# A change to a kernel

A Trainium2 kernel in raw Bass. Each change is traced through the code before it is run; then its result is given, and at the end why.

## The inputs

From the reference program:

~~~python
kernel_name = 'mk_recurrent_d1_jaxref_r8_073b31'
_drawn_inputs = setup_inputs
def setup_inputs(seed: int=0):
    np.random.seed(seed)
    _w = jnp.asarray
    def _L0_attn_setup():
        import jax, jax.numpy as jnp
        import numpy as np
        D_MODEL = 256
        NHEAD = 16
        LN_EPS = 1e-05
        key = jax.random.key(seed)
        ks = jax.random.split(key, 6)
        scale = 1.0 / np.sqrt(D_MODEL)
        return {'x': jax.random.normal(ks[0], (4, 512, D_MODEL), dtype=jnp.float32), 'Wq': jax.random.normal(ks[1], (D_MODEL, D_MODEL), dtype=jnp.float32) * scale, 'Wv': jax.random.normal(ks[2], (D_MODEL, D_MODEL), dtype=jnp.float32) * scale, 'Wg': jax.random.normal(ks[3], (D_MODEL, D_MODEL), dtype=jnp.float32) * scale, 'Wo': jax.random.normal(ks[4], (D_MODEL, D_MODEL), dtype=jnp.float32) * scale, 'beta': jnp.full((NHEAD,), -0.2, dtype=jnp.float32), 'ln_g': jnp.ones((D_MODEL,), dtype=jnp.float32), 'ln_b': jnp.zeros((D_MODEL,), dtype=jnp.float32)}
    _L0_attn_in = _L0_attn_setup()
    def _L0_ffn_setup():
        import jax, jax.numpy as jnp
        import numpy as np
        NUM_EXPERTS = 8
        TOP_K = 2
        key = jax.random.key(seed)
        ks = jax.random.split(key, 5)
        B, L, D, H = (2, 256, 256, 512)
        return {'layer_input': jax.random.normal(ks[0], (B, L, D), jnp.float32), 'router_weight': jax.random.normal(ks[1], (NUM_EXPERTS, D), jnp.float32) * 0.02, 'w_in': jax.random.normal(ks[2], (NUM_EXPERTS, 2 * H, D), jnp.float32) * 0.02, 'w_out': jax.random.normal(ks[3], (NUM_EXPERTS, D, H), jnp.float32) * 0.02, 'bias': jax.random.normal(ks[4], (D,), jnp.float32) * 0.02}
    _L0_ffn_in = _L0_ffn_setup()
    _d = {'L0_attn_x': _L0_attn_in['x'], 'L0_attn_Wq': _L0_attn_in['Wq'], 'L0_attn_Wv': _L0_attn_in['Wv'], 'L0_attn_Wg': _L0_attn_in['Wg'], 'L0_attn_Wo': _L0_attn_in['Wo'], 'L0_attn_beta': _L0_attn_in['beta'], 'L0_attn_ln_g': _L0_attn_in['ln_g'], 'L0_attn_ln_b': _L0_attn_in['ln_b'], 'L0_ffn_router_weight': _L0_ffn_in['router_weight'], 'L0_ffn_w_in': _L0_ffn_in['w_in'], 'L0_ffn_w_out': _L0_ffn_in['w_out'], 'L0_ffn_bias': _L0_ffn_in['bias']}
    _x0 = _d['L0_attn_x']
    _d['L0_attn_x'] = jax.random.normal(jax.random.fold_in(jax.random.key(seed), 1), (8, 512, 256), dtype=_x0.dtype)
    del _x0
    return _d
def setup_inputs(seed=0):
    import zlib
    import numpy as np
    out = dict(_drawn_inputs(seed))
    spreads = {'L0_attn_beta': (-0.20000000298023224, 0.6),
     'L0_attn_ln_g': (1.0, 0.6),
     'L0_attn_ln_b': (0.0, 0.8)}
    factors = {'L0_attn_Wq': 6.976,
     'L0_attn_Wv': 6.883,
     'L0_attn_Wg': 7.312,
     'L0_attn_Wo': 6.877,
     'L0_ffn_router_weight': 8.0,
     'L0_ffn_w_in': 8.0,
     'L0_ffn_w_out': 8.0,
     'L0_ffn_bias': 37.82}
    for name, (base, spread) in spreads.items():
        noise = np.random.default_rng([zlib.crc32(name.encode()), seed]).standard_normal(out[name].shape)
        drawn = base * np.exp(spread * noise) if base else spread * noise
        out[name] = jnp.asarray(drawn.astype(out[name].dtype))
    for name, factor in factors.items():
        out[name] = (out[name] * factor).astype(out[name].dtype)
    return out
~~~

## The kernel

This version passes the check below. Parts that the changes do not touch are left out, as marked.

~~~python
from contextlib import ExitStack
import numpy as np
import concourse.bass as bass
from concourse import mybir
F32, F16, I32 = mybir.dt.float32, mybir.dt.float16, mybir.dt.int32
ALU, ACT, AX = mybir.AluOpType, mybir.ActivationFunctionType, mybir.AxisListType
P = 128
B, S, D = 8, 512, 256
T = B * S
NT = T // P
KD = D // P
TPC = S // P
CH = B
NH = 16
E, HID, TOPK = 8, 512, 2
KH = HID // P
BLOCK = 256
SB = BLOCK // P
PAIRS = TOPK * T // BLOCK
SINGLES = E - 1
BLOCKS = PAIRS + SINGLES
UNIT_ROWS = P
LIST = PAIRS + E
REGION = T + BLOCK
SLOTS = E * REGION + BLOCK
META = 4
ROW = D + META
# ... lines 28 to 34 left out
GROUPS = 2
GT = NT // GROUPS
GC = CH // GROUPS
# ... lines 38 to 41 left out
N_SCATTERS = TOPK * NT
# ... lines 43 to 49 left out
def units(b):
    return SB if not isinstance(b, int) or b < PAIRS else 1
# ... lines 52 to 54 left out
    return sum(units(a) for a in range(i, b, 2))
# ... lines 56 to 58 left out
    return sum(units(a) for a in range(1 - i, b, 2))
def build(nc, x, wq, wv, wg, wo, beta, ln_g, ln_b, router, w_exp, bias, out):
    ctx = ExitStack()
    with ctx:
        def sb(name, shape, dt=F32):
            return ctx.enter_context(nc.sbuf_tensor(name, shape, dt))
        def sem(name):
            return ctx.enter_context(nc.semaphore(name))
        slots_dram = nc.dram_tensor("slots_dram", (SLOTS, ROW), F32).ap()
        y_dram = nc.dram_tensor("y_dram", (ROWS_OUT, D), F32).ap()
        w_raw = sb("w_raw", [P, E * EW])
        w_hi = w_raw[:, 0:E * EW // 2].bitcast(F16)
        w_lo = w_raw[:, E * EW // 2:E * EW].bitcast(F16)
# ... lines 72 to 77 stand in the diff
        WORK = 5 * KD * S + STAGES * PIECE
        work = sb("work", [P, WORK])
        at = [0]
        def part(raw, words):
            at[0] += words
            return raw[:, at[0] - words:at[0]]
        def recurrence_buffers(raw):
            n = KD * S
            return (part(raw, n).rearrange("p (m n) -> p m n", m=KD),
                    part(raw, n).rearrange("p (m n) -> p m n", m=KD),
                    part(raw, n // 2).bitcast(F16).rearrange("p (m n) -> p m n", m=KD),
                    part(raw, n // 2).bitcast(F16).rearrange("p (m n) -> p m n", m=KD))
        z = part(work, KD * S).rearrange("p (j d) -> p j d", d=D)
        gate = part(work, KD * S).rearrange("p (m n) -> p m n", m=KD)
        x_early = work[:, at[0]:WORK].rearrange("p (t d) -> p t d", d=D)
        early_buffers = recurrence_buffers(work)
        wst = part(work, STAGES * PIECE).rearrange("p (s n) -> p s n", s=STAGES)
# ... lines 95 to 101 stand in the diff
        g32 = [part(rows_raw, 2 * BLOCK).rearrange("p (m n) -> p m n", m=2) for _ in range(2)]
        g_hi = [part(rows_raw, KH * BLOCK // 2).bitcast(F16).rearrange("p (m n) -> p m n", m=KH)
                for _ in range(2)]
        g_lo = [part(rows_raw, KH * BLOCK // 2).bitcast(F16).rearrange("p (m n) -> p m n", m=KH)
                for _ in range(2)]
        ys = [part(rows_raw, SB * D).rearrange("p (s d) -> p s d", d=D) for _ in range(2)]
        is_first, gate_c, dest_f = [[part(rows_raw, SB) for _ in range(2)] for _ in range(3)]
        dest = [part(rows_raw, SB).bitcast(I32) for _ in range(2)]
        one_in = part(rows_raw, SINGLES * META).rearrange("p (n r) -> p n r", r=META)
# ... lines 111 to 135 left out
        blk_s, blk_row_f, blk_e8, pair_row, pair_e, is_pair = [routing((LIST,), "b") for _ in range(6)]
# ... lines 137 to 152 left out
        ident32 = sb("ident32", [P, P])
# ... lines 154 to 162 left out
        blk_off = sb("blk_off", [1, BLOCKS], I32)
        blk_row = sb("blk_row", [1, BLOCKS], I32)
        pos_i = [sb(f"pos_i{c}", [P, NT], I32) for c in range(TOPK)]
        bankA, bankB, bankC, bankD = [
            ctx.enter_context(nc.psum_tensor(f"bank{n}", [P, 2, 512], F32)) for n in "ABCD"]
        AB = [bankA, bankB]
# ... lines 169 to 182 stand in the diff
        wst_loaded = [sem(f"wst_loaded{i}") for i in range(STAGES)]
        consts, pool_step = sem("consts"), sem("pool_step")
        rt_hi, rt_split = sem("rt_hi"), sem("rt_split")
# ... lines 186 to 192 stand in the diff
        blocks_ready, rows_scattered, pads_filled = map(
            sem, ("blocks_ready", "rows_scattered", "pads_filled"))
        v_ps, q_ps, g_ps, yt_ps, zt_ps, o_ps = map(
            sem, ("v_ps", "q_ps", "g_ps", "yt_ps", "zt_ps", "o_ps"))
        states_ready, prod_ready, ybn_done, yaggr_done, y_var, y_rstd, z_ready = map(
            sem, ("states_ready", "prod_ready", "ybn_done", "yaggr_done", "y_var", "y_rstd", "z_ready"))
        w_ready, gate_ready, p_ready, p_hi_ready, p_lo_ready, s_ready = map(
            sem, ("w_ready", "gate_ready", "p_ready", "p_hi_ready", "p_lo_ready", "s_ready"))
# ... lines 201 to 208 stand in the diff
            sem, ("one_h_ps", "one_sil", "one_g", "one_gt_ps", "one_g_hi", "one_split"))
        meta_ready, one_meta_loaded, one_meta_ready, dest_ready = map(
            sem, ("meta_ready", "one_meta_loaded", "one_meta_ready", "dest_ready"))
        y_scattered = [sem(f"y_scattered{i}") for i in range(2)]
        y_loaded = [sem(f"y_loaded{c}") for c in range(CH)]
        moe_silu, gated, dve_added = map(sem, ("moe_silu", "gated", "dve_added"))
        stored = sem("stored")
        x_v = x.rearrange("(t p) d -> p t d", p=P)
# ... lines 217 to 222 stand in the diff
        def _(sp):
            def load_x(g):
                for i in range(2):
                    if not isinstance(g, int) or g >= 2:
                        sp.wait_ge(x_loaded[i], g * 8)
                    sp.dma_start(xst[:, bass.ds(g * TPC + i * TPC, TPC), :],
                                 x_v[:, bass.ds(g * TPC + i * TPC, TPC), :]).then_inc(x_loaded[i], 16)
            repeat(sp, 2, CH, 2, load_x)
            def load_w(c):
                for i in range(PIECES):
                    if not isinstance(c, int) or c * PIECES + i >= STAGES:
                        sp.wait_ge(w_lo_ready, c * PIECES + (i + 1 - STAGES))
# ... lines 235 to 240 stand in the diff
            sp.dma_start(y_v[:, NT, :], bias).then_inc(y_started, 16)
            for c in range(1, 3):
                load_w(c)
            with sp.Fori(3, W_CHUNKS) as c:
                load_w(c)
            sp.wait_ge(blocks_ready, 1)
            no_tokens = fill32[:, :].unsqueeze(1).to_broadcast([P, SB, ROW])
            sp.dma_start(slots_v[:, E * REGION // P:, :], no_tokens).then_inc(pads_filled, 16)
            for e in range(E):
                row = sp.value_load(pad_row[0:1, e:e + 1], min_val=0, max_val=SLOTS - BLOCK)
                sp.dma_start(slots_dram[bass.ds(row, BLOCK), :].rearrange("(s p) r -> p s r", p=P),
                             no_tokens).then_inc(pads_filled, 16)
# ... lines 253 to 265 stand in the diff
                for c in range(b - 2, min(b, X_EARLY)) if isinstance(b, int) and b >= 2 else ():
                    if c == 0:
                        sp.wait_ge(w_lo_ready, W_CHUNKS * PIECES)
                        sp.wait_ge(o_ps, CH)
                    tiles = slice(c * TPC, (c + 1) * TPC)
                    sp.dma_start(x_early[:, tiles, :], x_v[:, tiles, :]).then_inc(x_early_loaded, 16)
# ... lines 272 to 279 stand in the diff
                load_slots(b, b % 2)
            sp.wait_ge(y_ps, BLOCKS)
            sp.dma_start(x_late, x_v[:, X_EARLY * TPC:, :]).then_inc(x_late_loaded, 16)
            for i in range(2):
                sp.wait_ge(y_scattered[i], 16 * scatters_before(BLOCKS, i))
            for c in range(CH):
                sp.dma_start(res[c], y_v[:, c * TPC:(c + 1) * TPC, :]).then_inc(y_loaded[c], 16)
            for c in range(CH):
                sp.wait_ge(dve_added, c + 1)
                sp.dma_start(out_v[:, c * TPC:(c + 1) * TPC, :], res[c]).then_inc(stored, 16)
            sp.wait_ge(stored, 16 * CH)
        @block.gpsimd
        def _(pool):
# ... lines 293 to 311 left out
            def rstd(i, var_ready, count, out_ready):
# ... lines 313 to 317 left out
                pool.tensor_tensor(stat[i][:, 2, :], stat[i][:, 2, :], stat[i][:, 1, :],
                                   ALU.mult).then_inc(out_ready, 1)
# ... lines 320 to 337 left out
            for g in range(AHEAD - 1, CH):
                if g >= AHEAD:
                    pool.wait_ge(x_norm, g + 1 - AHEAD)
                rstd(g % AHEAD, x_var, g + 1, x_rstd)
            scatters = [(pos_i[k][:, t:t + 1], rows[:, t, :]) for t in range(NT) for k in range(TOPK)]
            def scatter(first, end):
                for a in range(first, end):
                    slot, row = scatters[a]
                    if a % (TOPK * GT) == 0:
                        pool.wait_ge(routed, a // (TOPK * GT) + 1)
                    pool.indirect_dma_start(
                        out=slots_dram, out_offset=bass.IndirectOffsetOnAxis(slot, 0),
                        in_=row, in_offset=None,
                        bounds_check=SLOTS - 1, oob_is_err=False).then_inc(rows_scattered, 16)
            done = SCATTERS_FIRST
            scatter(0, done)
            for c in range(CH):
                if c >= 1:
                    pool.wait_ge(z_ready, c)
                rstd(0, y_var, c + 1, y_rstd)
                end = min(done + SCATTERS_EACH, N_SCATTERS)
                scatter(done, end)
# ... lines 360 to 381 stand in the diff
                pool.tensor_tensor(one_first, one_in[:, :, 0], blk_e[:, PAIRS:BLOCKS], ALU.subtract)\
                    .then_inc(pool_step, 1)
                pool.wait_ge(pool_step, before + 1)
                pool.tensor_scalar(one_first, one_first, 0.0, None, ALU.is_equal).then_inc(pool_step, 1)
                pool.wait_ge(pool_step, before + 2)
                pool.tensor_tensor(one_gate, one_in[:, :, 1], one_first, ALU.mult).then_inc(pool_step, 1)
                pool.wait_ge(pool_step, before + 3)
                pool.tensor_tensor(one_gate, one_gate, one_in[:, :, 2], ALU.add)
                pool.tensor_copy(one_dest, one_in[:, :, 3]).then_inc(one_meta_ready, 1)
            def scatter_y(b, i, first=False):
                ones = isinstance(b, int) and b >= PAIRS
                pool.wait_ge(y_sb, b + 1)
                if first:
                    pool.wait_ge(y_started, 16 * (NT // (2 * TPC) + 1))
                else:
                    pool.wait_ge(y_scattered[1 - i], 16 * scatters_other(b, i))
                if not ones:
                    pool.wait_ge(meta_ready, b + 1)
# ... lines 400 to 402 left out
                    pool.tensor_copy(dest[i][:, :], dest_f[i][:, :]).then_inc(dest_ready, 1)
# ... lines 404 to 411 left out
            pool.wait_ge(rows_scattered, 16 * N_SCATTERS)
# ... lines 413 to 426 left out
        def _(act):
# ... lines 428 to 436 left out
            act.activation(rt[:, :, 0, :], rt_st[:, :, :], ACT.Copy, scale=WSCALE).then_inc(rt_hi, 1)
            def norm_x(g):
# ... lines 439 to 468 stand in the diff
                act.wait_ge(zt_ps, c)
                if not isinstance(c, int) or c >= 2:
                    act.wait_ge(p_lo_ready, KD * (c - 1))
                for m in range(KD):
                    act.activation(w[:, m, :], bankD[:, m, :], ACT.Identity, bias=cols[:, 2, m:m + 1],
                                   scale=cols[:, 1, m:m + 1]).then_inc(w_ready, 1)
            def split_p(c, buffers=early_buffers):
                _, w, p_hi, _ = buffers
                if not isinstance(c, int) or c >= 2:
                    act.wait_ge(o_ps, c - 1)
                for m in range(KD):
                    act.wait_ge(p_ready, KD * (c - 1) + m + 1)
                    act.activation(p_hi[:, m, :], w[:, m, :], ACT.Copy).then_inc(p_hi_ready, 1)
            def convert_w(c, i):
                act.wait_ge(wst_loaded[i % STAGES], c * (PIECES // STAGES * 16) + (i // STAGES * 16 + 16))
                act.activation(w_hi[:, bass.ds((c * PIECES + i) * PIECE, PIECE)], wst[:, i % STAGES, :],
                               ACT.Copy, scale=WSCALE).then_inc(w_hi_ready, 1)
            def keep_s(c):
                act.wait_ge(o_ps, c)
# ... lines 488 to 494 stand in the diff
                    split_p(c)
                act.wait_ge(g_ps, c + 1)
                if later:
                    act.wait_ge(p_ready, KD * c)
# ... lines 499 to 508 stand in the diff
                for j in range(TPC):
                    last = act.activation(z[:, j, :], bankD[:, j // 2, j % 2 * D:j % 2 * D + D],
                                          ACT.Identity, bias=stat[0][:, 2, j:j + 1],
                                          scale=stat[0][:, 1, j:j + 1])
# ... lines 513 to 527 stand in the diff
                if before >= 1:
                    act.wait_ge(g_ready, b * 2 - 1 + j)
                act.activation(sil[j][:, :, 0:n], AB[j][:, :, 0:n], ACT.Silu,
                               scale=1.0 / WSCALE).then_inc(sil_ready, 1)
                act.wait_ge(g_ready, b * 2 + j + 1)
                if before >= 2:
# ... lines 534 to 554 stand in the diff
                halves(b + 1, 1, 2)
            for b in range(PAIRS - 2, PAIRS):
                halves(b, b % 2, 2)
            for n in range(SINGLES):
                b, i = PAIRS + n, (PAIRS + n) % 2
                act.wait_ge(one_h_ps, n + 1)
                if n < 2:
                    act.wait_ge(g_ready, 2 * PAIRS - 1 + n)
# ... lines 563 to 570 stand in the diff
            for c in range(CH):
                act.wait_ge(y_loaded[c], 16)
                act.activation(res[c], res[c], ACT.Silu).then_inc(moe_silu, 1)
        @block.vector
        def _(dve):
# ... lines 576 to 580 left out
            def stats_x(g):
# ... lines 582 to 585 left out
                for j in range(TPC):
                    last = dve.bn_stats(bn[i][:, j, :], xst[:, g * TPC + j, :])
                last.then_inc(bn_done, 1)
                dve.wait_ge(bn_done, g + 1)
                if g >= AHEAD:
                    dve.wait_ge(x_rstd, g + 1 - AHEAD)
# ... lines 592 to 601 stand in the diff
            dve.scalar_tensor_tensor(rt[:, :, 1, :], rt_st[:, :, :], WSCALE, rt[:, :, 0, :],
                                     ALU.mult, ALU.subtract).then_inc(rt_split, 1)
# ... lines 604 to 606 left out
            dve.tensor_scalar(cols[:, 3, :], cols[:, 3, :], 0.5, 0.5, ALU.mult, ALU.add)\
               .then_inc(lam_ready, 1)
            def choose(g):
                tiles = slice(g * GT, (g + 1) * GT)
# ... lines 611 to 614 left out
                dve.wait_ge(logits_done, (g + 1) * GC)
# ... lines 616 to 626 left out
                dve.tensor_tensor(chosen[:, g, :, :].rearrange("p e t -> p t e"), oh[0][:, tiles, :],
                                  oh[1][:, tiles, :], ALU.add).then_inc(chosen_ready, 1)
# ... lines 629 to 637 left out
            def place(g):
                tiles = slice(g * GT, (g + 1) * GT)
# ... lines 640 to 651 left out
                dve.tensor_scalar(rows[:, tiles, D + 1], th[:, tiles], 1.0 / WSCALE, None, ALU.mult)
                dve.tensor_scalar(rows[:, tiles, D + 2], th[:, tiles], -0.5 / WSCALE, 0.5 / WSCALE,
                                  ALU.mult, ALU.add).then_inc(routed, 1)
                if g == 0:
                    step(dve.tensor_tensor(base[:, :], region[:, :], run[:, 0, :, GT - 1], ALU.add))
# ... lines 657 to 663 stand in the diff
                    dve.scalar_tensor_tensor(wat_lo[:, :, :, :], wat_st, WSCALE, wat_hi[:, :, :, :],
                                             ALU.mult, ALU.subtract).then_inc(wat_lo_ready, 1)
                if g == GC + 1:
# ... lines 667 to 683 left out
            def list_blocks():
# ... lines 685 to 711 left out
                step(dve.scalar_tensor_tensor(blk_row_f[:, :], n_pair[:, 0:1].to_broadcast([P, LIST]), 2.0,
                                              blk_s[:, :], ALU.mult, ALU.add))
                dve.tensor_tensor(pair_row[:, :], pair_row[:, :], blk_row_f[:, :], ALU.subtract)
                step(dve.tensor_tensor(pair_e[:, :], pair_e[:, :], blk_e8[:, :], ALU.subtract))
                dve.tensor_tensor(pair_row[:, :], pair_row[:, :], is_pair[:, :], ALU.mult)
# ... lines 717 to 724 stand in the diff
                dve.tensor_tensor(pad_row[:, :], region[0:1, :], n_e[0:1, :], ALU.add)\
                   .then_inc(blocks_ready, 1)
            dve.wait_ge(lam_ready, 1)
            def recur(c, convert=True):
                states, _, _, _ = early_buffers
                later = not isinstance(c, int) or c >= 1
# ... lines 731 to 740 left out
                for i in range(PIECES if convert else 0):
                    dve.wait_ge(w_hi_ready, (c - 1) * PIECES + (i + 1))
                    piece = bass.ds(((c - 1) * PIECES + i) * PIECE, PIECE)
                    dve.scalar_tensor_tensor(w_lo[:, piece], wst[:, i % STAGES, :], WSCALE, w_hi[:, piece],
                                             ALU.mult, ALU.subtract).then_inc(w_lo_ready, 1)
                dve.wait_ge(q_ps, c + 1)
                dve.wait_ge(states_ready, c + 1)
                dve.scalar_tensor_tensor(states, bankB[:, :, :], 1.0 / WSCALE ** 2, states,
                                         ALU.mult, ALU.mult).then_inc(prod_ready, 1)
# ... lines 750 to 770 left out
                dve.wait_ge(z_ready, c) if later else dve.wait_ge(x_norm, CH)
# ... lines 772 to 775 left out
            def times_gate(c):
                _, w, _, _ = early_buffers
                for m in range(KD):
                    dve.wait_ge(w_ready, KD * (c - 1) + m + 1)
                    if m == 0:
                        dve.wait_ge(gate_ready, c)
                    dve.tensor_tensor(w[:, m, :], w[:, m, :], gate[:, m, :], ALU.mult).then_inc(p_ready, 1)
            def low_p(c):
                _, w, p_hi, p_lo = early_buffers
                for m in range(KD):
                    dve.wait_ge(p_hi_ready, KD * (c - 1) + m + 1)
                    dve.tensor_tensor(p_lo[:, m, :], w[:, m, :], p_hi[:, m, :], ALU.subtract)\
                       .then_inc(p_lo_ready, 1)
            recur(0, False)
            recur(1)
            with dve.Fori(2, W_CHUNKS + 1, 1) as c:
# ... lines 792 to 802 stand in the diff
                dve.scalar_tensor_tensor(g32[j][:, :, 0:n], sil[j][:, :, 0:n], 1.0 / WSCALE,
                                         AB[j][:, :, BLOCK:BLOCK + n],
                                         ALU.mult, ALU.mult).then_inc(g_ready, 1)
                dve.wait_ge(g_hi_ready, b * 2 + j + 1)
                dve.tensor_tensor(g_lo[i][:, 2 * j:2 * j + 2, 0:n], g32[j][:, :, 0:n],
                                  g_hi[i][:, 2 * j:2 * j + 2, 0:n], ALU.subtract).then_inc(g_split, 1)
            def gate_y(b, i, first):
                dve.wait_ge(y_ps, b + 1)
# ... lines 811 to 813 left out
                else:
                    dve.wait_ge(meta_ready, b + 1)
                if not first:
                    dve.wait_ge(y_scattered[i], 16 * scatters_before(b, i))
                gates = one_gate[:, b - PAIRS:b - PAIRS + 1] if ones else gate_c[i]
                for s in range(units(b)):
# ... lines 820 to 832 stand in the diff
            low_p(CH)
            halves(1, 1)
            gate_y(0, 0, True)
            with dve.Fori(2, PAIRS - 3, 2) as b:
                halves(b, 0)
# ... lines 838 to 843 left out
            for n in range(SINGLES):
                b, i = PAIRS + n, (PAIRS + n) % 2
                dve.wait_ge(one_sil, n + 1)
                if n >= 2:
# ... lines 848 to 855 stand in the diff
                   .then_inc(one_split, 1)
            gate_y(BLOCKS - 1, (BLOCKS - 1) % 2, False)
# ... lines 858 to 873 left out
        def _(pe):
            def three(out_ap, pairs, hi_l, lo_l, hi_r, lo_r):
                todo = [(a(k), b(k)) for k in pairs for a, b in ((hi_l, hi_r), (hi_l, lo_r), (lo_l, hi_r))]
                for n, (lhsT, rhs) in enumerate(todo):
# ... lines 878 to 894 stand in the diff
                                         xnT[:, g, q, j * P:j * P + P],
                                         rt[:, q % KD, :, :].rearrange("p h e -> p (h e)"),
                                         start=(q == 0), stop=(q == 2 * KD - 1))
                return last
            def count_ranks(g):
                pe.wait_ge(chosen_ready, g + 1)
                chosen_g = chosen[:, g, :, :].rearrange("p e t -> p (e t)")
                pe.matmul(rank_ps[:, g, :, :].rearrange("p e t -> p (e t)"), not_before[:, :], chosen_g,
                          start=True, stop=True)
                pe.matmul(total_ps[:, g, :, :].rearrange("p e t -> p (e t)"), ones16[:, :], chosen_g,
                          start=True, stop=True).then_inc(ranks_done, 1)
            def project_half(bank, a, c, m):
                return three(bank[:, m, :], range(KD),
                             lambda k: wat_hi[:, a, k, m * P:m * P + P],
                             lambda k: wat_lo[:, a, k, m * P:m * P + P],
                             lambda k: xnT[:, bass.ds(c, 1), k, :].rearrange("p a n -> p (a n)"),
                             lambda k: xnT[:, bass.ds(c, 1), KD + k, :].rearrange("p a n -> p (a n)"))
# ... lines 912 to 930 stand in the diff
                for j in range(TPC):
                    for m in range(KD):
                        last = pe.transpose(bankD[:, m, j * P:j * P + P], z[:, j, m * P:m * P + P],
                                            ident32[:, :])
                last.then_inc(zt_ps, 1)
            def project_out(c):
                _, _, p_hi, p_lo = early_buffers
# ... lines 938 to 945 left out
            def recur(c, last=False):
                states, _, _, _ = early_buffers
                later = not isinstance(c, int) or c >= 1
                if later:
                    pe.wait_ge(prod_ready, c)
                project(bankB, 0, c).then_inc(q_ps, 1)
                if later:
                    transpose_z(c)
                if not isinstance(c, int) or c >= 2:
                    pe.wait_ge(s_ready, c - 1)
                if later:
                    project(bankC, 2, c).then_inc(g_ps, 1)
                pe.wait_ge(prod_ready, c + 1)
                if later:
                    pe.wait_ge(w_ready, KD * c)
                for j in range(TPC):
                    for m in range(KD):
                        y_t = pe.transpose(bankD[:, j // 2, j % 2 * D + m * P:j % 2 * D + m * P + P],
                                            states[:, m, j * P:j * P + P], ident32[:, :])
                y_t.then_inc(yt_ps, 1)
                if not last:
                    pe.wait_ge(states_ready, c + 1)
                    project(bankA, 1, c + 1).then_inc(v_ps, 1)
                if later:
                    pe.wait_ge(gate_ready, c + 1)
                    project_out(c)
            project(bankA, 1, 0).then_inc(v_ps, 1)
            count_ranks(1)
            repeat(pe, 1, CH - 1, 1, recur)
# ... lines 975 to 989 stand in the diff
                for m in (2 * j, 2 * j + 1):
                    for half in range(2):
                        col = half * HID + m * P
                        last = three(AB[j][:, m % 2, half * BLOCK:half * BLOCK + units(b) * P], range(KD),
                                     lambda k: w_hi[:, bass.ds(off + (k * 2 * HID + col), P)],
# ... lines 995 to 997 left out
                last.then_inc(h_ps, 1)
            def outputs(b, i, off, first):
                if isinstance(b, int) and b >= PAIRS:
                    pe.wait_ge(one_split, b - PAIRS + 1)
# ... lines 1002 to 1005 left out
                else:
                    pe.wait_ge(y_sb, b - 1)
                for s in range(units(b)):
                    last = three(bankC[:, i, s * D:s * D + D], range(KH),
                                 lambda k: g_hi[i][:, k, s * P:s * P + P],
                                 lambda k: g_lo[i][:, k, s * P:s * P + P],
# ... lines 1012 to 1040 stand in the diff
            with pe.Fori(2, PAIRS - 3, 2) as b:
                one_block(b, 0)
                one_block(b + 1, 1)
            for b in range(PAIRS - 2, PAIRS):
                one_block(b, b % 2)
            def row_hidden(n, i, off):
                if n < 2:
                    pe.wait_ge(g_ready, 2 * PAIRS - 1 + n)
# ... lines 1049 to 1056 left out
                last.then_inc(one_h_ps, 1)
            def transpose_g(n, i):
                pe.wait_ge(one_g, n + 1)
                for k in range(KH):
                    last = pe.transpose(gt_ps(i)[:, k, :], flat(g32[i])[:, k * P:k * P + P], ident32[:, :])
                last.then_inc(one_gt_ps, 1)
# ... lines 1063 to 1072 stand in the diff
                    off = weights_at(b + 1)
                transpose_g(n, i)
            outputs(BLOCKS - 1, (BLOCKS - 1) % 2, off_before, False)
# ... lines 1076 to 1105 left out
~~~

## The check

Each version is built for the chip and then run in the instruction-level simulator with its race detector on. The run must end, and the outputs must be finite and agree with the reference within bounds. A version can fail by a data race, a semaphore race, a deadlock, NaN or inf, wrong values, a read of memory that it has not written, or a refusal by the build. The simulator fills memory that was never written with NaN and refuses most reads of bytes that still belong to an earlier tile.

## Change 1, to the kernel above

~~~diff
--- before.py
+++ after.py
@@ -72,6 +72,7 @@
         xst = w_raw[:, E * EW - NT * D:E * EW].rearrange("p (t d) -> p t d", d=D)
         rows_raw = sb("rows_raw", [P, NT * ROW])
         rows = rows_raw[:, :].rearrange("p (t r) -> p t r", r=ROW)
+        rows16 = rows_raw[:, :].bitcast(F16).rearrange("p (t r) -> p t r", r=2 * ROW)
         xs_raw = sb("xs_raw", [P, NT * D])
         xnT = xs_raw[:, :].bitcast(F16).rearrange("p (c q n) -> p c q n", c=CH, q=2 * KD)
         s_all = xs_raw[:, :].rearrange("p (t d) -> p t d", d=D)
@@ -95,7 +96,7 @@
         assert at[0] == WORK and X_EARLY * TPC * D == WORK - 2 * KD * S
         wat_st = work[:, 0:4 * KD * D].rearrange("p (a k d) -> p a k d", a=4, k=KD)
         at[0] = 0
-        slot_in = [part(rows_raw, SB * ROW).rearrange("p (s r) -> p s r", r=ROW) for _ in range(2)]
+        meta_in = [part(rows_raw, SB * META).rearrange("p (s r) -> p s r", r=META) for _ in range(2)]
         xT = [part(rows_raw, KD * BLOCK).bitcast(F16).rearrange("p (q n) -> p q n", q=2 * KD)
               for _ in range(2)]
         sil = [part(rows_raw, 2 * BLOCK).rearrange("p (m n) -> p m n", m=2) for _ in range(2)]
@@ -169,14 +170,10 @@
         logits_ps = bankD[:, 0, :].rearrange("p (t h e) -> p t h e", t=NT, h=2)
         rank_ps = bankD[:, 1, 0:E * NT].rearrange("p (g e t) -> p g e t", g=GROUPS, e=E)
         total_ps = bankD[:, 1, E * NT:2 * E * NT].rearrange("p (g e t) -> p g e t", g=GROUPS, e=E)
-        slots_ps = [bankD[:, i, :].rearrange("p (k n) -> p k n", k=KD) for i in range(2)]
         def gt_ps(i):
             return AB[i][:, 0, :].rearrange("p (m n) -> p m n", m=KH)
         def flat(a):
             return a.rearrange("p m n -> p (m n)")
-        first_slots_ps = [bankB[:, i, :].rearrange("p (k n) -> p k n", k=KD) for i in range(2)]
-        def slots_ps_of(b, i):
-            return first_slots_ps[i] if isinstance(b, int) and b < 2 else slots_ps[i]
         x_loaded = [sem(f"x_loaded{i}") for i in range(2)]
         rt_loaded, wat_loaded, cols_loaded, y_started = map(
             sem, ("rt_loaded", "wat_loaded", "cols_loaded", "y_started"))
@@ -186,7 +183,8 @@
         lam_th, lam_ready = sem("lam_th"), sem("lam_ready")
         wat_hi_ready, wat_lo_ready = sem("wat_hi_ready"), sem("wat_lo_ready")
         bn_done, x_var, x_rstd, x_norm = map(sem, ("bn_done", "x_var", "x_rstd", "x_norm"))
-        xt_ps, xt_hi_ready, xt_lo_ready = map(sem, ("xt_ps", "xt_hi_ready", "xt_lo_ready"))
+        x_hi_ready, x_lo_ready = sem("x_hi_ready"), sem("x_lo_ready")
+        xt_loaded = [sem(f"xt_loaded{g}") for g in range(CH)]
         logits_done, route_step, chosen_ready, ranks_done = map(
             sem, ("logits_done", "route_step", "chosen_ready", "ranks_done"))
         tops_ready, th_ready, routed = map(sem, ("tops_ready", "th_ready", "routed"))
@@ -201,8 +199,8 @@
         w_hi_ready, w_lo_ready = sem("w_hi_ready"), sem("w_lo_ready")
         x_early_loaded, x_late_loaded = sem("x_early_loaded"), sem("x_late_loaded")
         slot_loaded = [sem(f"slot_loaded{i}") for i in range(2)]
-        slot_t_ps, slot_hi_ready, slot_lo_ready, h_ps, y_ps, y_sb = map(
-            sem, ("slot_t_ps", "slot_hi_ready", "slot_lo_ready", "h_ps", "y_ps", "y_sb"))
+        meta_loaded = [sem(f"meta_loaded{i}") for i in range(2)]
+        h_ps, y_ps, y_sb = map(sem, ("h_ps", "y_ps", "y_sb"))
         sil_ready, g_ready, g_hi_ready, g_split = map(
             sem, ("sil_ready", "g_ready", "g_hi_ready", "g_split"))
         one_h_ps, one_sil, one_g, one_gt_ps, one_g_hi, one_split = map(
@@ -217,6 +215,7 @@
         out_v = out.rearrange("(t p) d -> p t d", p=P)
         y_v = y_dram.rearrange("(t p) d -> p t d", p=P)
         slots_v = slots_dram.rearrange("(n p) r -> p n r", p=P)
+        slots16 = slots_dram.bitcast(F16)
         w_exp_v = w_exp.rearrange("p (n w) -> p n w", w=PIECE)
         block = ctx.enter_context(nc.Block())
         @block.sync
@@ -235,6 +234,11 @@
                     sp.dma_start(wst[:, i % STAGES, :], w_exp_v[:, bass.ds(c * PIECES + i, 1), :].rearrange(
                         "p a w -> p (a w)")).then_inc(wst_loaded[i % STAGES], 16)
             load_w(0)
+            for g in range(CH):
+                sp.wait_ge(x_lo_ready, g + 1)
+                for j in range(TPC):
+                    sp.dma_start_transpose(xnT[:, g, :, j * P:j * P + P], rows16[:, g * TPC + j, 0:2 * D])\
+                      .then_inc(xt_loaded[g], 16)
             for t in range(0, NT, 2 * TPC):
                 sp.dma_start(y_v[:, t:t + 2 * TPC, :], bias.unsqueeze(1).to_broadcast([P, 2 * TPC, D]))\
                   .then_inc(y_started, 16)
@@ -253,13 +257,19 @@
             sp.wait_ge(pads_filled, 16 * (E + 1))
             sp.wait_ge(rows_scattered, 16 * N_SCATTERS)
             def load_slots(b, i):
-                if not isinstance(b, int) or b >= 2:
-                    sp.wait_ge(slot_t_ps, b - 1)
-                if not isinstance(b, int) or 2 <= b < PAIRS + 2:
-                    sp.wait_ge(meta_ready, b - 1)
-                row = sp.value_load(blk_row[0:1, bass.ds(b, 1)], min_val=0, max_val=E * REGION // P)
-                sp.dma_start(slot_in[i][:, 0:units(b), :], slots_v[:, bass.ds(row, units(b)), :])\
+                if isinstance(b, int) and b >= PAIRS + 2:
+                    sp.wait_ge(one_h_ps, b - PAIRS - 1)
+                elif not isinstance(b, int) or b >= 2:
+                    sp.wait_ge(h_ps, b * 2 - 2)
+                n = units(b) * P
+                row = sp.value_load(blk_row[0:1, bass.ds(b, 1)], min_val=0, max_val=E * REGION)
+                sp.dma_start_transpose(xT[i][:, :, 0:n], slots16[bass.ds(row, n), 0:2 * D])\
                   .then_inc(slot_loaded[i], 16)
+                if not isinstance(b, int) or b < PAIRS:
+                    if not isinstance(b, int) or b >= 2:
+                        sp.wait_ge(meta_ready, b - 1)
+                    sp.dma_start(meta_in[i], slots_dram[bass.ds(row, BLOCK), D:ROW]
+                                 .rearrange("(s p) r -> p s r", p=P)).then_inc(meta_loaded[i], 16)
             def two(b):
                 load_slots(b, 0)
                 load_slots(b + 1, 1)
@@ -272,8 +282,8 @@
                 if isinstance(b, int) and b == X_EARLY + 1:
                     for n in range(SINGLES):
                         row = sp.value_load(blk_row[0:1, PAIRS + n:PAIRS + n + 1], min_val=0,
-                                            max_val=E * REGION // P)
-                        sp.dma_start(one_in[:, n:n + 1, :], slots_v[:, bass.ds(row, 1), D:ROW])\
+                                            max_val=E * REGION)
+                        sp.dma_start(one_in[:, n, :], slots_dram[bass.ds(row, P), D:ROW])\
                           .then_inc(one_meta_loaded, 16)
             repeat(sp, X_EARLY + 3, PAIRS, 2, two)
             for b in range(PAIRS, BLOCKS):
@@ -360,22 +370,22 @@
                 done = end
             n_meta = n[0]
             def meta(b, i, first):
-                pool.wait_ge(slot_loaded[i], b * 8 + 16 if i == 0 else b * 8 + 8)
+                pool.wait_ge(meta_loaded[i], b * 8 + 16 if i == 0 else b * 8 + 8)
                 if not first:
                     pool.wait_ge(y_sb, b - 1)
                 e_b = blk_e[:, bass.ds(b, 1)].to_broadcast([P, SB])
-                pool.tensor_tensor(is_first[i][:, :], slot_in[i][:, :, D], e_b, ALU.subtract)\
+                pool.tensor_tensor(is_first[i][:, :], meta_in[i][:, :, 0], e_b, ALU.subtract)\
                     .then_inc(pool_step, 1)
                 pool.wait_ge(pool_step, b * 3 + n_meta + 1)
                 pool.tensor_tensor(spare[:, i:i + 1], spare[:, 6:7], spare[:, 6:7], ALU.add)
                 pool.tensor_scalar(is_first[i][:, :], is_first[i][:, :], 0.0, None, ALU.is_equal)\
                     .then_inc(pool_step, 1)
                 pool.wait_ge(pool_step, b * 3 + n_meta + 2)
-                pool.tensor_tensor(gate_c[i][:, :], slot_in[i][:, :, D + 1], is_first[i][:, :], ALU.mult)\
+                pool.tensor_tensor(gate_c[i][:, :], meta_in[i][:, :, 1], is_first[i][:, :], ALU.mult)\
                     .then_inc(pool_step, 1)
                 pool.wait_ge(pool_step, b * 3 + n_meta + 3)
-                pool.tensor_tensor(gate_c[i][:, :], gate_c[i][:, :], slot_in[i][:, :, D + 2], ALU.add)
-                pool.tensor_copy(dest_f[i][:, :], slot_in[i][:, :, D + 3]).then_inc(meta_ready, 1)
+                pool.tensor_tensor(gate_c[i][:, :], gate_c[i][:, :], meta_in[i][:, :, 2], ALU.add)
+                pool.tensor_copy(dest_f[i][:, :], meta_in[i][:, :, 3]).then_inc(meta_ready, 1)
             def meta_ones():
                 pool.wait_ge(one_meta_loaded, 16 * SINGLES)
                 before = n_meta + 3 * PAIRS
@@ -439,30 +449,31 @@
                 i = g % AHEAD
                 act.wait_ge(x_rstd, g + 1)
                 for j in range(g * TPC, (g + 1) * TPC):
-                    last = act.activation(rows[:, j, 0:D], xst[:, j, :], ACT.Identity,
+                    last = act.activation(xst[:, j, :], xst[:, j, :], ACT.Identity,
                                           bias=stat[i][:, 2, j % TPC:j % TPC + 1],
                                           scale=stat[i][:, 1, j % TPC:j % TPC + 1])
                 last.then_inc(x_norm, 1)
-            def high_xt(g, i):
-                act.wait_ge(xt_ps, g + 1)
-                act.activation(xnT[:, g, 0:KD, :], AB[i][:, :, :], ACT.Copy).then_inc(xt_hi_ready, 1)
+            def high_x(g):
+                act.wait_ge(x_norm, g + 1)
+                tiles = slice(g * TPC, (g + 1) * TPC)
+                act.activation(rows16[:, tiles, 0:D], xst[:, tiles, :], ACT.Copy).then_inc(x_hi_ready, 1)
             def route_gates(g):
                 tiles = slice(g * GT, (g + 1) * GT)
                 act.wait_ge(tops_ready, g + 1)
                 act.activation(th[:, tiles], th[:, tiles], ACT.Tanh, scale=0.5 / WSCALE).then_inc(th_ready, 1)
             norm_x(0)
+            high_x(0)
             act.wait_ge(cols_loaded, 48)
             act.activation(cols[:, 3, :], cols[:, 0, :], ACT.Tanh, scale=0.5).then_inc(lam_th, 1)
             for g in range(1, CH):
                 norm_x(g)
-                high_xt(g - 1, 1 - g % 2)
+                high_x(g)
                 if g == GC + 1:
                     act.wait_ge(wat_loaded, 64)
                     act.activation(wat_hi[:, :, :, :], wat_st, ACT.Copy, scale=WSCALE)\
                        .then_inc(wat_hi_ready, 1)
                 if g == GC + 2:
                     route_gates(0)
-            high_xt(CH - 1, 1)
             route_gates(1)
             def affine(c, buffers=early_buffers):
                 _, w, _, _ = buffers
@@ -488,7 +499,7 @@
                 act.activation(s_all[:, bass.ds(c * TPC - TPC, TPC), :].rearrange("p t d -> p (t d)"),
                                bankC[:, :, :].rearrange("p a b -> p (a b)"), ACT.Copy,
                                scale=1.0 / WSCALE).then_inc(s_ready, 1)
-            def recur(c, convert=True, last=False):
+            def recur(c, convert=True):
                 later = not isinstance(c, int) or c >= 1
                 if later:
                     affine(c)
@@ -499,10 +510,6 @@
                 act.activation(gate, bankC[:, :, :], ACT.Silu, scale=1.0 / WSCALE).then_inc(gate_ready, 1)
                 for i in range(PIECES if convert else 0):
                     convert_w(c, i)
-                if last:
-                    act.wait_ge(rows_scattered, 16 * N_SCATTERS)
-                    high_slots(0, 0, True)
-                    high_slots(1, 1, True)
                 act.wait_ge(y_rstd, c + 1)
                 if later:
                     act.wait_ge(zt_ps, c)
@@ -513,15 +520,6 @@
                 last.then_inc(z_ready, 1)
                 if later:
                     keep_s(c)
-            def high_slots(b, i, first):
-                act.wait_ge(slot_t_ps, b + 1)
-                if isinstance(b, int) and b >= PAIRS + 2:
-                    act.wait_ge(one_h_ps, b - PAIRS - 1)
-                elif not first:
-                    act.wait_ge(h_ps, b * 2 - 2)
-                n = units(b) * P
-                act.activation(xT[i][:, 0:KD, 0:n], slots_ps_of(b, i)[:, :, 0:n], ACT.Copy)\
-                   .then_inc(slot_hi_ready, 1)
             def half(b, i, j, before):
                 n = units(b) * P
                 act.wait_ge(h_ps, b * 2 + j + 1)
@@ -534,21 +532,19 @@
                     act.wait_ge(y_ps, b - 1)
                 act.activation(g_hi[i][:, 2 * j:2 * j + 2, 0:n], g32[j][:, :, 0:n], ACT.Copy)\
                    .then_inc(g_hi_ready, 1)
-            def halves(b, i, before, last=False):
+            def halves(b, i, before):
                 half(b, i, 0, before)
-                if not last:
-                    high_slots(b + 1, 1 - i, before == 0)
                 half(b, i, 1, before)
             repeat(act, 1, W_CHUNKS, 1, recur)
             recur(CH - 2, convert=False)
-            recur(CH - 1, convert=False, last=True)
+            recur(CH - 1, convert=False)
+            act.wait_ge(rows_scattered, 16 * N_SCATTERS)
             half(0, 0, 0, 0)
             affine(CH)
             half(0, 0, 1, 0)
             split_p(CH)
             half(1, 1, 0, 1)
             keep_s(CH)
-            high_slots(2, 0, False)
             half(1, 1, 1, 1)
             with act.Fori(2, PAIRS - 3, 2) as b:
                 halves(b, 0, 2)
@@ -563,8 +559,6 @@
                 else:
                     act.wait_ge(one_g, n - 1)
                 act.activation(flat(sil[i]), AB[i][:, 0, :], ACT.Silu, scale=1.0 / WSCALE).then_inc(one_sil, 1)
-                if n < SINGLES - 1:
-                    high_slots(b + 1, 1 - i, False)
                 act.wait_ge(one_gt_ps, n + 1)
                 act.wait_ge(y_ps, b - 1)
                 act.activation(g_hi[i][:, :, 0:P], gt_ps(i), ACT.Copy).then_inc(one_g_hi, 1)
@@ -592,10 +586,11 @@
                 for j in range(TPC):
                     last = dve.bn_aggr(mv[i][:, j, :], bn[i][:, j, :])
                 last.then_inc(x_var, 1)
-            def low_xt(g, i):
-                dve.wait_ge(xt_hi_ready, g + 1)
-                dve.tensor_tensor(xnT[:, g, KD:2 * KD, :], AB[i][:, :, :], xnT[:, g, 0:KD, :],
-                                  ALU.subtract).then_inc(xt_lo_ready, 1)
+            def low_x(g):
+                dve.wait_ge(x_hi_ready, g + 1)
+                tiles = slice(g * TPC, (g + 1) * TPC)
+                dve.tensor_tensor(rows16[:, tiles, D:2 * D], xst[:, tiles, :], rows16[:, tiles, 0:D],
+                                  ALU.subtract).then_inc(x_lo_ready, 1)
             dve.wait_ge(consts, 2)
             stats_x(0)
             dve.wait_ge(rt_hi, 1)
@@ -657,7 +652,7 @@
             for g in range(CH):
                 if g + AHEAD - 1 < CH:
                     stats_x(g + AHEAD - 1)
-                low_xt(g, g % 2)
+                low_x(g)
                 if g == GC:
                     choose(0)
                     dve.wait_ge(wat_hi_ready, 1)
@@ -717,8 +712,8 @@
                 step(dve.tensor_tensor(pair_e[:, :], pair_e[:, :], is_pair[:, :], ALU.mult))
                 dve.tensor_tensor(blk_row_f[:, :], blk_row_f[:, :], pair_row[:, :], ALU.add)
                 step(dve.tensor_tensor(blk_e8[:, :], blk_e8[:, :], pair_e[:, :], ALU.add))
-                dve.tensor_single_scalar(blk_row[:, :], blk_row_f[0:1, 0:BLOCKS], float(E * REGION // P),
-                                         ALU.min)
+                dve.tensor_scalar(blk_row[:, :], blk_row_f[0:1, 0:BLOCKS], float(E * REGION // P), float(P),
+                                  ALU.min, ALU.mult)
                 step(dve.tensor_single_scalar(blk_e8[:, :], blk_e8[:, :], float(E - 1), ALU.min))
                 dve.tensor_single_scalar(blk_off[:, :], blk_e8[0:1, 0:BLOCKS], float(EW), ALU.mult)
                 dve.tensor_single_scalar(blk_e[:, :], blk_e8[:, 0:BLOCKS], -16.0, ALU.add)
@@ -792,11 +787,6 @@
                 recur(c)
             recur(CH - 1, False)
             dve.wait_ge(rows_scattered, 16 * N_SCATTERS)
-            def low_slots(b, i):
-                dve.wait_ge(slot_hi_ready, b + 1)
-                n = units(b) * P
-                dve.tensor_tensor(xT[i][:, KD:2 * KD, 0:n], slots_ps_of(b, i)[:, :, 0:n],
-                                  xT[i][:, 0:KD, 0:n], ALU.subtract).then_inc(slot_lo_ready, 1)
             def half(b, i, j):
                 n = units(b) * P
                 dve.wait_ge(sil_ready, b * 2 + j + 1)
@@ -820,13 +810,9 @@
                     last = dve.tensor_scalar(ys[i][:, s, :], bankC[:, i, s * D:s * D + D],
                                              gates[:, s:s + 1], None, ALU.mult)
                 last.then_inc(y_sb, 1)
-            def halves(b, i, last=False):
+            def halves(b, i):
                 half(b, i, 0)
-                if not last:
-                    low_slots(b + 1, 1 - i)
                 half(b, i, 1)
-            low_slots(0, 0)
-            low_slots(1, 1)
             half(0, 0, 0)
             times_gate(CH)
             half(0, 0, 1)
@@ -848,8 +834,6 @@
                     dve.wait_ge(one_gt_ps, n - 1)
                 dve.scalar_tensor_tensor(flat(g32[i]), flat(sil[i]), 1.0 / WSCALE, AB[i][:, 1, :],
                                          ALU.mult, ALU.mult).then_inc(one_g, 1)
-                if n < SINGLES - 1:
-                    low_slots(b + 1, 1 - i)
                 gate_y(b - 1, 1 - i, False)
                 dve.wait_ge(one_g_hi, n + 1)
                 dve.tensor_tensor(g_lo[i][:, :, 0:P], gt_ps(i), g_hi[i][:, :, 0:P], ALU.subtract)\
@@ -878,17 +862,8 @@
                     last = pe.matmul(out_ap, lhsT, rhs, start=(n == 0), stop=(n == len(todo) - 1))
                 return last
             pe.wait_ge(consts, 2)
-            def transpose_x(g, i):
-                pe.wait_ge(x_norm, g + 1)
-                if g >= 2:
-                    pe.wait_ge(xt_lo_ready, g - 1)
-                for j in range(TPC):
-                    for k in range(KD):
-                        last = pe.transpose(AB[i][:, k, j * P:j * P + P],
-                                            rows[:, g * TPC + j, k * P:k * P + P], ident32[:, :])
-                last.then_inc(xt_ps, 1)
             def route_x(g):
-                pe.wait_ge(xt_lo_ready, g + 1)
+                pe.wait_ge(xt_loaded[g], 16 * TPC)
                 for j in range(TPC):
                     for q in range(2 * KD):
                         last = pe.matmul(logits_ps[:, g * TPC + j, :, :].rearrange("p h e -> p (h e)"),
@@ -912,19 +887,16 @@
             def project(bank, a, c):
                 project_half(bank, a, c, 0)
                 return project_half(bank, a, c, 1)
-            transpose_x(0, 0)
             pe.wait_ge(rt_split, 1)
-            for g in range(1, CH - 1):
-                transpose_x(g, g % 2)
-                if g == GC + 1:
-                    count_ranks(0)
-                if g < CH - 2:
-                    route_x(g - 1).then_inc(logits_done, 1)
+            for g in range(GC):
+                route_x(g).then_inc(logits_done, 1)
+            count_ranks(0)
+            route_x(GC).then_inc(logits_done, 1)
             pe.wait_ge(wat_lo_ready, 1)
             project_half(bankC, 2, 0, 0)
-            transpose_x(CH - 1, 1)
+            route_x(GC + 1).then_inc(logits_done, 1)
             project_half(bankC, 2, 0, 1).then_inc(g_ps, 1)
-            for g in range(CH - 3, CH):
+            for g in range(GC + 2, CH):
                 route_x(g).then_inc(logits_done, 1)
             def transpose_z(c):
                 pe.wait_ge(z_ready, c)
@@ -975,15 +947,8 @@
             recur(CH - 1, last=True)
             def weights_at(b):
                 return pe.value_load(blk_off[0:1, bass.ds(b, 1)], min_val=0, max_val=(E - 1) * EW)
-            def transpose_slots(b, i, first):
+            def slots_here(b, i):
                 pe.wait_ge(slot_loaded[i], b * 8 + 16 if i == 0 else b * 8 + 8)
-                if not first:
-                    pe.wait_ge(slot_lo_ready, b - 1)
-                for k in range(KD):
-                    for s in range(units(b)):
-                        last = pe.transpose(slots_ps_of(b, i)[:, k, s * P:s * P + P],
-                                            slot_in[i][:, s, k * P:k * P + P], ident32[:, :])
-                last.then_inc(slot_t_ps, 1)
             def hidden(b, i, j, off, first):
                 if not first:
                     pe.wait_ge(g_ready, b * 2 - 1 + j)
@@ -1012,29 +977,23 @@
                                  lambda k: w_hi[:, bass.ds(off + (KD * 2 * HID + k * D), D)],
                                  lambda k: w_lo[:, bass.ds(off + (KD * 2 * HID + k * D), D)])
                 last.then_inc(y_ps, 1)
-            def one_block(b, i, last=False):
+            def one_block(b, i):
                 off = weights_at(b)
-                pe.wait_ge(slot_lo_ready, b + 1)
+                slots_here(b, i)
                 hidden(b, i, 0, off, False)
-                if not last:
-                    transpose_slots(b + 1, 1 - i, False)
                 hidden(b, i, 1, off, False)
                 outputs(b - 1, 1 - i, weights_at(b - 1), False)
             def first_blocks():
-                transpose_slots(0, 0, True)
-                transpose_slots(1, 1, True)
                 pe.wait_ge(w_lo_ready, W_CHUNKS * PIECES)
                 off = weights_at(0)
-                pe.wait_ge(slot_lo_ready, 1)
+                slots_here(0, 0)
                 hidden(0, 0, 0, off, True)
                 transpose_z(CH)
-                pe.wait_ge(slot_lo_ready, 2)
                 hidden(0, 0, 1, off, True)
                 off = weights_at(1)
+                slots_here(1, 1)
                 hidden(1, 1, 0, off, False)
                 project_out(CH)
-                pe.wait_ge(w_ready, KD * CH)
-                transpose_slots(2, 0, False)
                 hidden(1, 1, 1, off, False)
                 outputs(0, 0, weights_at(0), True)
             first_blocks()
@@ -1063,10 +1022,8 @@
             off_before, off = weights_at(PAIRS - 1), weights_at(PAIRS)
             for n in range(SINGLES):
                 b, i = PAIRS + n, (PAIRS + n) % 2
-                pe.wait_ge(slot_lo_ready, b + 1)
+                slots_here(b, i)
                 row_hidden(n, i, off)
-                if n < SINGLES - 1:
-                    transpose_slots(b + 1, 1 - i, False)
                 outputs(b - 1, 1 - i, off_before, False)
                 off_before = off
                 if n < SINGLES - 1:
~~~

### Trace

1. Hunks in order.
- Adds `rows16`, an F16 view of `rows_raw`.
- `slot_in` becomes `meta_in`, META words per row.
- Drops `slots_ps` (bankD) and `first_slots_ps` (bankB).
- Semaphores: `xt_ps` family becomes `x_hi_ready`, `x_lo_ready`, `xt_loaded[g]`; the slot-transpose ones go; `meta_loaded[i]` arrives.
- Adds `slots16`, an F16 view of the DRAM slots.
- SP: 32 transposing DMAs into `xnT` after `load_w(0)`; slots by transposing DMA into `xT`; metadata by its own DMA; `one_in` source re-indexed.
- Pool: `meta` reads `meta_in`.
- ACT: normalises `xst` in place; `high_x` writes the F16 high half; `high_slots` goes; the `rows_scattered` wait moves.
- DVE: `low_x`; `blk_row` scaled by P; `low_slots` goes.
- PE: both transposes go; `route_x` waits on DMA; `slots_here`.

2. Layout of a row. ROW is 260 words, so 520 F16. High occupies F16 0..255 and low 256..511, which is words 0..255. Metadata sits in words 256..259. `rows[:, tiles, D + 1]` and its neighbours do not overlap the halves. A scatter carries both halves and metadata as 260 words, and `slots16[..., 0:2 * D]` reads exactly the halves.

3. Shape of the transposes. Source [128, 512] goes to `xnT[:, g, :, j*P:j*P+P]`, [128, 4, 128]. Quarter q receives columns q*128.., so q = 0,1 are high and 2,3 low, as `route_x` and `project_half` read them (`k`, `KD + k`). The Trainium skill's DMA page asks for HWDGE, an SBUF destination, 2-byte data, a multiple of 16 partitions and 32-byte alignment. SP issues it, F16, 128 rows; `j*256` bytes is aligned, and `meta_in` takes 16 words (64 bytes) before `xT`. For slots, 256 or 128 DRAM rows fill `xT[i][:, :, 0:n]`, column s*128+p. `meta_in` uses `"(s p) r -> p s r"`, the same token order. Both transpose streams are SP's, so no second stream is in flight.

4. Row indices. `blk_row` was in units of 128; min 272 times 128 gives at most 34816 = E*REGION. SLOTS is 35072, so 256 rows from the maximum end exactly at the end. All values are exact in fp32. The singles read `slots_dram[bass.ds(row, P), D:ROW]`, [128, 4], matching `one_in[:, n, :]`.

5. Does in-place `xst` meet another reader? `bn_stats` reads chunk g before `x_var`, then Pool's `x_rstd`, then ACT's `x_rstd` wait. `high_x` waits `x_norm >= g + 1`, though it is ACT's own result. `low_x` waits `x_hi_ready`. `xst` lies in words 16384..24575 of `w_raw`, assuming EW = 3072 from the weight offsets used; that is the `w_lo` half. DVE's own later `w_lo` writes wait on `w_hi_ready`, which ACT gives only after all `high_x`.

6. Do scatters see finished halves? x_lo → DMA → `xt_loaded` → `route_x` → `logits_done` → `choose` → `place` → `routed`. Pool waits `routed`, so every half is final and every transposing read of `rows16` has ended. `rows_scattered` therefore also orders SP's first `xT` writes and ACT's first `sil` write over `rows_raw`.

7. First phase, deadlock. PE: `route_x(0..3)`, then `count_ranks(0)` on `chosen_ready`. DVE reaches `choose(0)` at g = 4 after `low_x(4)`, needing logits_done 4, which needs x_lo_ready 4: already given. `wat_lo` needs ACT at g = 5, after `norm_x(5)`, which needs stats of chunk 5; DVE issues these before `low_x(4)` for AHEAD of at least 2. PE still waits `chosen_ready` before `route_x(4)` writes logits bank 0 again, so `choose(0)` and that write do not collide.

8. Is SP able to reach the transposes? `load_x` waits only on its own DMAs. `load_w(0)` waits on `w_lo_ready` when `i >= STAGES`. If PIECES exceeded STAGES, SP would stand at w_lo_ready >= 1, which DVE gives in `recur(1)`, after routing, which needs the transposes: a cycle. The constants are in omitted lines. `PIECES // STAGES * 16` only shows STAGES is meant to divide PIECES; equal values make chunk 0 wait-free. This remains open and is the main doubt; no printed line shows the inequality.

9. Semaphore counts. `xt_loaded[g]`: four DMAs, one wait for 64, no partial wait. `slot_loaded[0]`: b = 0 gives 16, b = 2 gives 32; `[1]`: b = 1 gives 16, b = 31 gives 256. The next DMA on a slot is issued after `h_ps >= 2b-2`, i.e. both halves of block b-2: b = 2 needs 2, b = 3 needs 4, b = 33 needs 64 = 2*PAIRS. For b = 34, `one_h_ps >= 1` is single 0, the same buffer; b = 38 needs 5, single 4. `meta_loaded` is guarded by `meta_ready >= b - 1`, block b-2, which is Pool's last read of `meta_in[i]`. No intermediate count is waited on.

10. Second phase, deadlock. SP at b = 2 waits h_ps 2, given by `hidden(0, 0, 1)`, which needs slot 0 and `transpose_z(CH)`. b = 3 waits 4, given by `hidden(1, 1, 1)` after `project_out(CH)`, needing only slot 1 and ACT/DVE work. Only then does SP wait `o_ps >= CH` for `x_early`; that is already reached in PE order. ACT's moved `rows_scattered` wait now follows `recur(CH - 1)`, so Pool's `y_rstd` and z are not held by it.

11. Waits lost with removed blocks. `hidden(0, 0, 0)` overwrites bankA and j = 1 bankB. PE's `recur(CH - 1)` waited `prod_ready >= CH`; DVE gives it from the bankB product after waiting on the states of that chunk, so both banks' readers are done. `w_ready >= KD*CH` guarded the bankD slot transposes; with those gone no printed PE write to bankD follows `transpose_z(CH)`. `keep_s` overwrites `xnT` chunk c-1 after `o_ps >= c`, past all PE reads of that chunk; the DMA into it was already waited for by `route_x`.

12. Pads. `no_tokens` is now read as F16 halves in its first 256 words. `fill32`'s contents are omitted; zero words would be zero in either view. Written extents are unchanged.

13. Weighing: data flow, counts, banks and addresses close. The riskiest new access is the DMA transpose into `xT` over live `rows_raw`, closed by `sp.wait_ge(rows_scattered, 16 * N_SCATTERS)` and later `h_ps`. The residual risks are the SP queue behind `load_w(0)` and unseen builder rules for the transposes. The printed lines show no fault, so a pass is expected.

Verdict before the run: it passes the check (chance of passing: 73 in 100).

### Result

The version passed the check. It also gave the right result on a Trainium2 chip.

## Why change 1 passed

A near version failed with a data race:

~~~text
PsumBankConflict: PSUM bank conflict (core 0): PE WRITE(bankD) and the earlier DVE READ(bankD) both use PSUM bank 6, partitions 0-31, and nothing orders them: the earlier instruction is DVE instruction #72 and engine PE is only synchronized with DVE instructions through #71.
Prior Instruction I-1889 : DVE TensorReduce wait:S[consts]>=3 out=[dt.float32@w_raw_set+7936:[[24576, 128], [1, 128]]] in=[dt.float32@bankD_set:[[1024, 128], [16, 16], [1, 8], [8, 2]]] op=AluOpType.add axis=AxisListType.X  update:S[route_step]++1
[cut]
~~~

From that version to this one:

~~~diff
--- before.py
+++ after.py
@@ -889,7 +889,8 @@
                 return project_half(bank, a, c, 1)
             pe.wait_ge(rt_split, 1)
-            for g in range(GC + 1):
+            for g in range(GC):
                 route_x(g).then_inc(logits_done, 1)
             count_ranks(0)
+            route_x(GC).then_inc(logits_done, 1)
             pe.wait_ge(wat_lo_ready, 1)
             project_half(bankC, 2, 0, 0)
~~~

The easiest place to break was the order of `route_x(GC)` and `count_ranks(0)`. Every `route_x` writes `logits_ps`, which is `bankD[:, 0, :]`, while `choose(0)` on DVE reads that bank. `choose(0)` needs `logits_done` at 4, so it starts once `route_x(0)` to `route_x(3)` are done. `route_x(4)` itself waits only on `xt_loaded[4]`. Through SP's wait on `x_lo_ready` that orders it after `low_x(4)`, but not after `choose(0)`, which DVE runs next.

`count_ranks(0)` begins with `pe.wait_ge(chosen_ready, g + 1)`, and `choose(0)` increments `chosen_ready` only on the instruction that adds `oh[0]` and `oh[1]`; the passing run shows that this comes after its read of the bank, in lines that are left out. Placed before `route_x(GC)`, it makes PE wait for that group's read.

The near version ran `for g in range(GC + 1)` before `count_ranks(0)`. Its message names a DVE add reduction over `bankD` with 16 tiles, 8 experts and 2 halves from offset 0: likely the one in `choose(0)`, though those lines are left out. `route_x(4)` writes tiles 16 to 19, so the columns differ; the bank, PSUM bank 6, is shared. The message counts that as a conflict, and the Trainium skill's PSUM page says the same: TensorE writing and VectorE reading one bank and quadrant collide even at disjoint columns.

Later, `choose(1)` waits for `logits_done` at 8, after the last `route_x`.

The trace in hindsight. The forecast was right. Step 7 decided it: "PE still waits `chosen_ready` before `route_x(4)` writes logits bank 0 again" is exactly what the near version lacked. Step 13 ranked the transpose into `xT` as riskiest, while the near run failed on the logits bank.

Step 6 overstates: "so every half is final and every transposing read of `rows16` has ended". The first scatters wait for `routed` at 1, which covers only group 0, chunks 0 to 3; `routed` at 2 covers the rest. Its conclusion for `xT` stands, because `rows_scattered` counts all the scatters.

Step 8 rested on left-out `PIECES` and `STAGES`; the run ended, so `load_w(0)` does not block the transposes. Step 12's `fill32` contents and the builder's transpose rules were also unprinted; the pass settles them for this run.

To carry over. When matmuls into a PSUM bank are reordered and another engine reads that bank between groups, check that PE waits on that reader's completion before the next write, even where the columns are disjoint.
